# A change to a kernel

A Trainium2 kernel in raw Bass. Each change is traced through the code before it is run; then its result is given, and at the end why.

## The inputs

From the reference program:

~~~python
kernel_name = 'mk_metaformer_d2_conv_nchw512_r4_7f288f'
~~~

The reference program's inputs, by name, type and shape:

~~~text
x: float32 [8, 128, 16, 16]
L0_conv_w_qkv: float32 [384, 128, 1, 1]
L0_conv_w_dw: float32 [384, 1, 5, 5]
L0_conv_w_pw: float32 [384, 8, 1, 1]
L0_conv_w_proj: float32 [128, 256, 1, 1]
L0_conv_bn_gamma: float32 [128]
L0_conv_bn_beta: float32 [128]
L0_conv_bn_mean: float32 [128]
L0_conv_bn_var: float32 [128]
L0_ffn_gate_w: float32 [8, 128]
L0_ffn_w1: float32 [8, 128, 512]
L0_ffn_b1: float32 [8, 512]
L0_ffn_w2: float32 [8, 512, 128]
L0_ffn_b2: float32 [8, 128]
L1_conv_wq: float32 [128, 128]
L1_conv_bq: float32 [128]
L1_conv_wk: float32 [128, 128]
L1_conv_bk: float32 [128]
L1_conv_wv: float32 [128, 128]
L1_conv_bv: float32 [128]
L1_conv_wo: float32 [128, 128]
L1_conv_bo: float32 [128]
L1_ffn_router_w: float32 [16, 128]
L1_ffn_gate_w: float32 [16, 128, 256]
L1_ffn_up_w: float32 [16, 128, 256]
L1_ffn_down_w: float32 [16, 256, 128]
~~~

## The kernel

This version passes the check below. Parts that the changes do not touch are left out, as marked.

~~~python
from contextlib import ExitStack
import concourse.bass as bass
from concourse import mybir
F32 = mybir.dt.float32
F16 = mybir.dt.float16
I32 = mybir.dt.int32
ALU = mybir.AluOpType
ACT = mybir.ActivationFunctionType
AX = mybir.AxisListType
C = 128
B, HW = 8, 16
S = HW * HW
T = B * S
CH = 512
NCH = T // CH
TT = T // 128
# ... lines 17 to 27 left out
CWR = 3
# ... lines 29 to 32 left out
E0, F0 = 8, 512
E1, F1 = 16, 256
# ... lines 35 to 40 left out
UPS, HBUF, BEHIND = 4, 4, 4
EXPERT, BLOCK = 0, 1
NB = 2 * T // 128
# ... lines 44 to 49 left out
P_BANKS = (3, 6)
MASKED = -1e30
TAP = KS * HW + G8
TAP_PARTS = [(GT, GT + GU), (GT + GU, GT + 2 * GU), (GT + 2 * GU, 2 * GT), (2 * GT, 3 * GT), (0, GT)]
def metaformer(nc, x, x_tok, qkv_w, taps_in, late_w, w1, w2, b2, up1, down1, out):
# ... lines 55 to 57 left out
    with ctx:
        def sb(name, shape, dt=F32, own=ctx):
            return own.enter_context(nc.sbuf_tensor(name, shape, dt))
        def sem(name):
            return ctx.enter_context(nc.semaphore(name))
        bank = [ctx.enter_context(nc.psum_tensor(f"bank{i}", [128, CH], F32)) for i in range(8)]
        ident = sb("ident", [128, 128])
        center = sb("center", [128, 128])
        mean_w = sb("mean_w", [128, 1])
        ones = sb("ones", [128, 128])
        before = sb("before", [128, 128], F16)
        ones16 = sb("ones16", [128, 128], F16)
        place_id = sb("place_id", [128, 128, 2 * TT], F16)
# ... lines 71 to 77 stand in the diff
        blk16 = sb("blk16", [128, 128])
        rank = sb("rank", [128, E1])
        eps = sb("eps", [128, 3])
# ... lines 81 to 84 left out
        SM = {n: i for i, n in enumerate(
# ... lines 86 to 89 left out
        bn = sb("bn", [128, 4])
# ... lines 91 to 93 left out
        xs = sb("xs", [128, T])
        wide = sb("wide", [128, 2 * T])
        xn, xc = wide[:, 0:T], wide[:, T:2 * T]
        y_acc = wide
        ln_sq = sb("ln_sq", [128, T])
        ln_r = sb("ln_r", [128, 2, TT])
        tok_ss = sb("tok_ss", [128, TT])
# ... lines 101 to 107 stand in the diff
        hots = sb("hots", [128, 2, E1, TT])
        chosen = sb("chosen", [128, E1, TT], F16)
        tiles_in = sb("tiles_in", [128, 2, 128], F16)
        ends = sb("ends", [128, E1])
        item = sb("item", [128, 5, NI1])
        beyond = sb("beyond", [128, NI1, E1 - 1])
        col_id = sb("col_id", [128, 1])
        rv = sb("rv", [128, 8, TT])
# ... lines 116 to 120 left out
        token = [sb(f"token{r}", [128, NB], I32) for r in range(2)]
        items = [sb(f"items{r}", [1, 2, NI1 + 1], I32) for r in range(2)]
        place_of = sb("place_of", [128, NB], I32)
# ... lines 124 to 172 left out
        bn_step = sem("bn_step")
# ... lines 174 to 185 left out
        att_turned, att_out = sem("att_turned"), sem("att_out")
        proj_mm, x1_ready = sem("proj_mm"), sem("x1_ready")
        rt_chain, rt_diff, rt_exp = sem("rt_chain"), sem("rt_diff"), sem("rt_exp")
        router_mm, router_out = sem("router_mm"), sem("router_out")
        wov_mm, wov_out = sem("wov_mm"), sem("wov_out")
        tok_logits, tok_sqd = sem("tok_logits"), sem("tok_sqd")
        tok_root, tok_scale = sem("tok_root"), sem("tok_scale")
        rt_mask, rt_prefix, rt_place, rt_value = sem("rt_mask"), sem("rt_prefix"), sem("rt_place"), sem("rt_value")
        rt_weights, rt_totals, rt_tiles_in = sem("rt_weights"), sem("rt_totals"), sem("rt_tiles_in")
        acc_zero = sem("acc_zero")
        rt_inverse, rt_table = sem("rt_inverse"), sem("rt_table")
        rows_mm, rows_copied = sem("rows_mm"), sem("rows_copied")
# ... lines 198 to 219 left out
        x3_ready = sem("x3_ready")
# ... lines 221 to 230 left out
        def build_weights(engine, u, i):
# ... lines 232 to 237 left out
            engine.tensor_tensor(
# ... lines 239 to 242 left out
                ALU.mult).then_inc(cw_built[i % 2], 1)
        IN_BOUNDS = "experts are counts of E - 1 comparisons, and a block is an item's number less its expert, kept in range"
# ... lines 245 to 248 left out
        def engine_values(which, table, most):
            return nc.values_load_multi_w_load_instructions(
# ... lines 251 to 263 stand in the diff
            queue.wait_ge(moe[r].scattered, 16 * NB)
            for c in range(NCH):
                queue.dma_start(chunk((xc, ln_sq)[k], c).rearrange("p (t c) -> p t c", c=C),
                                y_dram[r][k * T + c * CH:k * T + (c + 1) * CH, :]
                                .rearrange("(t p) c -> p t c", p=128)).then_inc(y_in[c], 16)
        @block.sync
        def _(sp):
            def x_load(c):
                sp.dma_start(chunk(xs, c), chunk(x, c)).then_inc(x_in, 16)
            def xt_load(c):
                sp.dma_start(chunk(xc, c), chunk(x_tok, c)).then_inc(xt_in[c], 16)
# ... lines 275 to 280 left out
            def rows_store(r):
                for c in range(NCH):
                    sp.wait_ge(rows_copied, TT * r + 4 * c + 4)
                    sp.dma_start(tok_dram[r][c * CH:(c + 1) * CH, :].rearrange("(t p) c -> p t c", p=128),
                                 chunk(ln_sq, c).rearrange("p (t c) -> p t c", c=C)).then_inc(rows_out[r], 16)
# ... lines 286 to 326 left out
        def _(pool):
# ... lines 328 to 347 left out
            for e in range(E1):
                pool.memset(rank[:, e:e + 1], float(E1 - e)).then_inc(tables, 1)
            pool.memset(before[:, :], 1.0).then_inc(tables, 1)
            pool.wait_ge(tables, E1 + 1)
# ... lines 352 to 364 left out
            pool.wait_ge(tables, E1 + 10)
            pool.affine_select(out=end_cols[:, :, :], in_=end_cols[:, :, :], compare_op=ALU.is_gt, fill=0.0,
                               base=TT, pattern=[[-128, 2], [TT, E1]], channel_multiplier=-1).then_inc(tables, 1)
            for c in range(NCH):
                rows = chunk(xc, c).rearrange("p (t c) -> p t c", c=C)
                pool.wait_ge(x_inv, c + 1)
                pool.tensor_tensor(rows, rows, ln_r[:, 1, 4 * c:4 * c + 4].unsqueeze(2).broadcast_to([128, 4, C]),
                                   ALU.mult).then_inc(x_scaled, 1)
            for u in range(len(UNITS)):
# ... lines 374 to 379 left out
                if u == CWR + 1:
                    table(passed[:, :, :], [[128, NI1], [-128, E1 - 1]], 0, 0)
                    pool.wait_ge(tables, E1 + 14)
                    pool.affine_select(out=passed[:, :, :], in_=passed[:, :, :], compare_op=ALU.is_ge, fill=1e6,
                                       base=NB - 1, pattern=[[-1, NI1], [1, E1 - 1]], channel_multiplier=0)\
                        .then_inc(tables, 1)
            def moe_pool(r, E):
                m = moe[r]
# ... lines 388 to 394 stand in the diff
                    pool.indirect_dma_start(
                        out=x_rows[:, j % RING, :], out_offset=None, in_=tok_dram[r],
                        in_offset=bass.IndirectOffsetOnAxis(ap=token[r][:, j:j + 1], axis=0))\
                        .then_inc(gathered[j % RING], 16)
                pool.wait_ge(rt_table, 4 * r + 4)
                for s in range(NB):
# ... lines 401 to 405 left out
            def join(c):
                pool.wait_ge(y_weighed, 4 * c + 4)
                pool.wait_ge(y_added, 4 * c + 4)
                pool.tensor_tensor(chunk(xs, c), chunk(xc, c), chunk(ln_sq, c), ALU.add).then_inc(x_moe, 1)
            def normalise(c):
                inv = ln_r[:, 1, 4 * c:4 * c + 4]
                pool.wait_ge(ln_inv, c + 1)
                pool.tensor_tensor(chunk(xc, c).rearrange("p (t c) -> p t c", c=C),
                                   chunk(xs, c).rearrange("p (t c) -> p t c", c=C),
                                   inv.unsqueeze(2).broadcast_to([128, 4, C]), ALU.mult).then_inc(ln_norm, 1)
# ... lines 416 to 423 left out
        def _(act):
# ... lines 425 to 427 left out
            def ln_root_of(c):
                act.wait_ge(ln_aggr, 4 * c + 4)
                act.activation(ln_r[:, 0, 4 * c:4 * c + 4], x_mv[:, 4 * c:4 * c + 4, 1], ACT.Sqrt, bias=eps[:, 0:1])\
                    .then_inc(ln_root, 1)
# ... lines 432 to 438 left out
            for c in range(NCH):
                tiles = slice(4 * c, 4 * c + 4)
# ... lines 441 to 451 left out
            def kv_copy(h, b):
# ... lines 453 to 458 left out
                src = bank[2 + i % 2][:, :].rearrange("p (j q) -> p j q", j=4)
                act.activation(kvT[:, i % 2, 0:2, 0:128], src[:, 0:2, :], ACT.Relu)
                act.activation(kvT[:, i % 2, 2:4, 0:128], src[:, 2:4, :], ACT.Copy).then_inc(kv_copied, 1)
            def att_copy(h, b):
                i = h * B + b
                act.wait_ge(att_turned, i + 1)
                act.activation(att[h][:, b * S:(b + 1) * S].rearrange("p (y x) -> p x y", x=HW),
                               bank[4 + (i + 1) % 2][:, S:2 * S].rearrange("p (x y) -> p x y", x=HW),
                               ACT.Copy).then_inc(att_out, 1)
            for s in range(GU * len(UNITS)):
                if s == 12:
                    act.wait_ge(w_in, 16)
                    act.activation(bn[:, 0:1], vec("var"), ACT.Sqrt, bias=eps[:, 2:3]).then_inc(bn_step, 1)
# ... lines 472 to 478 left out
                if u == LAST:
# ... lines 480 to 483 left out
                    act.activation(conv_out[:, LAST % 2, i, :], bank[(LAST + i) % 2][:, i * 128:(i + 1) * 128],
                                   ACT.Relu if UNITS[LAST][0] == 0 else ACT.Copy).then_inc(conv_copied, 1)
# ... lines 486 to 488 left out
                elif s % GU == GU - 1:
# ... lines 490 to 492 left out
                    act.activation(conv_out[:, u % 2, :, :], bank[u % 2][:, :].rearrange("p (g n) -> p g n", g=GU),
                                   ACT.Relu if UNITS[u][0] == 0 else ACT.Copy).then_inc(conv_copied, 1)
# ... lines 495 to 500 left out
            for n in range(B + Q_LEAD):
                if n < B:
                    act.activation(q_rows[:, n, :, :].rearrange("p x y -> p (x y)"),
                                   heads_agg[0][:, :, :, n].rearrange("p x y -> p (x y)"), ACT.Copy).then_inc(q_copied, 1)
                if n >= Q_LEAD:
                    att_copy(1, n - Q_LEAD)
            def token_scales(r):
                E = (E0, E1)[r]
# ... lines 509 to 524 stand in the diff
                act.wait_ge(rt_diff, r + 1)
                act.activation(rv[:, 3, :], rv[:, 2, :], ACT.Exp).then_inc(rt_exp, 1)
            def token_rows(r):
# ... lines 528 to 543 stand in the diff
                    item_values(mybir.EngineType.Activation, r, EXPERT, NI, E - 1, es, LOADS * (n + 1))
                    if n < NI:
                        e = es[n]
                        if n >= 3:
                            act.wait_ge(m.up, n - 2)
                        act.activation(w_block[:, n % 3, :], (w_up0, w_up1)[r][:, bass.ds(e * F0, F0)], ACT.Copy).then_inc(m.w, 1)
# ... lines 550 to 573 left out
            def norm_columns(c):
                act.wait_ge(ln_turned, c + 1)
                act.activation(chunk(xn, c), bank[4 + c % 2][:, :], ACT.Copy).then_inc(ln_out, 1)
            def query_key_copy(c):
                for j, (dst, b) in enumerate(((sq_q, "bq"), (sq_k, "bk"))):
                    act.wait_ge(sq_qk_mm, 2 * c + j + 1)
                    act.activation(chunk(dst, c), bank[6 + j][:, :], ACT.Identity, bias=vec(b)).then_inc(sq_qk_out, 1)
# ... lines 581 to 583 left out
            moe_act(0, E0, NI0)
# ... lines 585 to 588 left out
            weigh_first(0, 1)
            ln_root_of(0)
            weigh_first(0, 2)
# ... lines 592 to 602 stand in the diff
                query_key_copy(c)
            for i in range(B + 2):
                if i < B:
                    st = sq_st[:, i % 3, :, :]
                    act.wait_ge(sq_max, i + 1)
                    act.activation(st[:, 1, :], st[:, 0, :], ACT.Copy, scale=-ATT_SCALE).then_inc(sq_nmax, 1)
# ... lines 609 to 615 left out
                if i >= 2:
# ... lines 617 to 620 left out
                    act.activation(sq_pT[:, k % 2, :, :],
                                   bank[P_BANKS[k % 2]][:, :].rearrange("p (m n) -> p m n", m=2),
                                   ACT.Copy).then_inc(sq_copied, 1)
# ... lines 624 to 632 left out
        def _(dve):
# ... lines 634 to 653 left out
            def mask(h, b):
# ... lines 655 to 660 left out
                dve.tensor_scalar(kvm[:, b, 128:128 + NH], blk16[:, 0:128:HD], kv[:, 128:129], None,
                                  ALU.mult).then_inc(kv_masked, 1)
            def divide(h, b):
                i = h * B + b
                nd = bank[nd_bank(i)][:, 0:2 * (128 + NH)].rearrange("p (j n) -> p j n", j=2)
                d0, d1 = den[:, i % 2, 0, :, :], den[:, i % 2, 1, :, :]
                dve.wait_ge(nd_mm, i + 1)
                dve.tensor_scalar(d0, nd[:, :, 128:128 + NH], DIV_EPS, None, ALU.add).then_inc(den_step, 1)
                dve.wait_ge(den_step, 2 * i + 1)
                dve.reciprocal(d1, d0).then_inc(den_step, 1)
                dve.wait_ge(den_step, 2 * i + 2)
                if i >= 2:
                    dve.wait_ge(att_turned, i - 1)
                dve.tensor_tensor(att_rows[:, i % 2, :, :].rearrange("p j (h d) -> p j h d", d=HD),
                                  nd[:, :, 0:128].rearrange("p j (h d) -> p j h d", d=HD),
                                  d1.unsqueeze(3).broadcast_to([128, 2, NH, HD]), ALU.mult)\
                    .then_inc(att_div, 1)
# ... lines 678 to 681 left out
            for s in range(GU * len(UNITS)):
# ... lines 683 to 685 left out
                                      heads_raw[0][:, :, :, :].rearrange("p x y b -> p b (x y)"), 0.0, None, ALU.max)\
                        .then_inc(q_relued, 1)
# ... lines 688 to 700 stand in the diff
                    dve.wait_ge(wov_mm, 1)
                    dve.tensor_tensor(bvo[:, :], bank[7][:, 128:129], vec("bo"), ALU.add)
# ... lines 703 to 709 left out
            dve.wait_ge(bn_step, 1)
            dve.reciprocal(bn[:, 1:2], bn[:, 0:1]).then_inc(bn_step, 1)
            dve.wait_ge(bn_step, 2)
            dve.tensor_tensor(bn[:, 2:3], vec("gamma"), bn[:, 1:2], ALU.mult).then_inc(bn_step, 1)
            dve.wait_ge(bn_step, 3)
            dve.tensor_tensor(bn[:, 3:4], vec("mean"), bn[:, 2:3], ALU.mult).then_inc(bn_step, 1)
            dve.wait_ge(bn_step, 4)
            dve.tensor_tensor(bn[:, 3:4], vec("beta"), bn[:, 3:4], ALU.subtract).then_inc(bn_step, 1)
# ... lines 718 to 733 stand in the diff
                ins.then_inc(rt_chain, 1)
                dve.wait_ge(rt_chain, n_rt[0])
# ... lines 736 to 779 stand in the diff
                step(dve.tensor_tensor(both, both, slot.unsqueeze(1).broadcast_to([128, 2, E, TT]), ALU.mult))
                step(dve.tensor_reduce(slot_i[:, :].rearrange("p (k t) -> p k t", k=2),
                                       both.rearrange("p k e t -> p k t e"), AX.X, ALU.max))
                step(dve.tensor_tensor(slot_parts[:, :, :], slot_i[:, :].unsqueeze(1).broadcast_to([128, 2, 2 * TT]),
                                       low_high[:, :, :], ALU.bitwise_and))
                step(dve.tensor_copy(place[:, :, :, :].rearrange("p h k t -> p h (k t)"), slot_parts[:, :, :]))
                def pairs(t, n):
                    return t.rearrange("p k t -> p (k t)").unsqueeze(1).broadcast_to([128, n, 2 * TT])
                step(dve.tensor_tensor(block_hot[:, 0:NB, :], block_id[:, :, :], pairs(place[:, 1, :, :], NB),
                                       ALU.is_equal))
                dve.tensor_tensor(block_val[:, 0:NB, :], block_hot[:, 0:NB, :], pairs(pair_id[:, :, :], NB),
                                  ALU.mult).then_inc(rt_value, 1)
                for k in range(2):
                    dve.tensor_tensor(place_hot[:, :, k * TT:(k + 1) * TT], place_id[:, :, k * TT:(k + 1) * TT],
                                      place[:, 0, k, :].unsqueeze(1).broadcast_to([128, 128, TT]),
                                      ALU.is_equal).then_inc(rt_place, 1)
                step(dve.tensor_copy(ends[:, 0:E], prefix[:, 256:256 + E]))
                NI = item_count(E)
                gone = beyond[:, 0:NI, 0:E - 1]
# ... lines 799 to 813 stand in the diff
                gone = beyond[:, 0:NI, 0:E - 1]
                e_f, b_f, first, count, mask = (item[:, i, 0:NI] for i in range(5))
                end_at = ends[:, 0:E - 1].unsqueeze(1).broadcast_to([128, NI, E - 1])
                step(dve.tensor_scalar(first, b_f, 128.0, col_id[:, :], ALU.mult, ALU.add))
                step(dve.tensor_tensor(gone, end_at, first.unsqueeze(2).broadcast_to([128, NI, E - 1]), ALU.is_le))
                step(dve.tensor_reduce(count, gone, AX.X, ALU.add))
                step(dve.tensor_tensor(mask, count, e_f, ALU.is_equal))
            def pair_weights(r):
# ... lines 822 to 825 left out
                dve.tensor_tensor(pair_w[:, 1, :], ex, pair_w[:, 0, :], ALU.mult).then_inc(rt_weights, 1)
            def moe_vector(r, E, NI, w_up):
# ... lines 828 to 830 left out
                dve.wait_ge(rt_table, 4 * (r + 1))
                place = []
                dve.wait_ge(acc_zero, r + 1)
                for n in range(NI + BEHIND):
# ... lines 835 to 839 left out
                    if 0 <= n - 1 < NI:
                        j = n - 1
                        if r == 0:
# ... lines 843 to 845 left out
                            dve.tensor_tensor(h_in[:, j % HBUF, :].rearrange("p (k s) -> p k s", k=M0),
                                              bank[2 + j % UPS][:, :].rearrange("p (k s) -> p k s", k=M0),
                                              wT[:, W_SM, bass.ds((place[j] & (E - 1)) * M0 + B1ROW, M0)].unsqueeze(2)
                                              .broadcast_to([128, M0, 128]), ALU.add).then_inc(m.h_in, 1)
                        else:
# ... lines 851 to 853 left out
                            dve.tensor_tensor(h_cols[:, j % HBUF, 0:F1], h_in[:, j % HBUF, 0:F1],
                                              bank[2 + j % UPS][:, F1:2 * F1], ALU.mult).then_inc(m.h_in, 1)
# ... lines 856 to 872 left out
            def moe_sum(r, c):
                dve.wait_ge(y_in[c], 32 * (r + 1))
                dve.wait_ge(y_turned, NCH * r + c + 1)
                for i in range(4 * c, 4 * c + 4):
                    rows = slice(i * 128, (i + 1) * 128)
                    dve.scalar_tensor_tensor(out=ln_sq[:, rows], in0=ln_sq[:, rows], scalar=pair_w[:, 1, i:i + 1],
                                             in1=bank[c][:, (i % 4) * 128:(i % 4 + 1) * 128],
                                             op0=ALU.mult, op1=ALU.add).then_inc(y_added, 1)
            def join_last(c):
                dve.wait_ge(y_weighed, TT + 4 * c + 4)
                dve.wait_ge(y_added, TT + 4 * c + 4)
                dve.tensor_tensor(chunk(xs, c), chunk(xc, c), chunk(ln_sq, c), ALU.add).then_inc(x_moe, 1)
            def ln_stats_of(c):
                dve.wait_ge(x_moe, c + 1)
                for i in range(4 * c, 4 * c + 4):
                    dve.bn_stats(x_stat[:, i, :], xs[:, i * 128:(i + 1) * 128]).then_inc(ln_stats, 1)
# ... lines 889 to 893 left out
                dve.reciprocal(ln_r[:, 1, 4 * c:4 * c + 4], ln_r[:, 0, 4 * c:4 * c + 4]).then_inc(ln_inv, 1)
            def value_rows(c):
# ... lines 896 to 913 stand in the diff
                    dve.tensor_reduce(sq_st[:, i % 3, 0, :], bank[i % 3][:, :].rearrange("p (j m) -> p j m", j=2),
                                      AX.X, ALU.max).then_inc(sq_max, 1)
                if i == 0:
                    value_rows(3)
                if 1 <= i <= B:
# ... lines 919 to 925 left out
                    for j in range(2):
                        dve.tensor_scalar(sq_pn[:, k % 2, j, :], sq_p[:, k % 3, j, :],
                                          st[:, 3, j:j + 1], None, ALU.mult).then_inc(sq_norm, 1)
                if 3 <= i < B + 3:
                    k = i - 3
# ... lines 931 to 936 stand in the diff
            for c in range(NCH + 1):
                if c < NCH:
# ... lines 939 to 942 left out
        def _(pe):
            pe.wait_ge(norm_consts, 9)
            def keep_clock(b, n):
                for _ in range(n):
                    pe.matmul(bank[b][:, :], ident[:, :], ones[:, :].unsqueeze(1).broadcast_to([128, 4, 128]),
                              start=True, stop=True)
            def turn_norm(c):
# ... lines 950 to 952 left out
                for i in range(4 * c, 4 * c + 4):
                    mm = pe.transpose(bank[4 + c % 2][:, (i % 4) * 128:(i % 4 + 1) * 128],
                                      xc[:, i * 128:(i + 1) * 128], ident[:, :])
                mm.then_inc(ln_turned, 1)
# ... lines 957 to 964 left out
            def turn_x(c):
# ... lines 966 to 968 left out
                for i in range(4 * c, 4 * c + 4):
                    mm = pe.transpose(bank[4 + c % 2][:, (i % 4) * 128:(i % 4 + 1) * 128],
                                      xc[:, i * 128:(i + 1) * 128], ident[:, :])
                mm.then_inc(x_turned, 1)
# ... lines 973 to 982 left out
            def turn_kv(h, b):
# ... lines 984 to 986 left out
                for j in range(4):
                    kv = (heads_raw, heads_agg)[h][1 + j // 2]
                    mm = pe.transpose(bank[2 + i % 2][:, j * 128:(j + 1) * 128],
                                      kv[:, (j % 2) * 8:(j % 2) * 8 + 8, :, b], ident[:, :])
                mm.then_inc(kv_turned, 1)
            def kv_product(h, b):
# ... lines 993 to 998 left out
                for j in range(2):
                    mm = pe.matmul(bank[4 + i % 2][:, 0:129], kvT[:, i % 2, j, 0:128],
                                   kvT[:, i % 2, 2 + j, 0:129], start=(j == 0), stop=(j == 1))
                mm.then_inc(kv_mm, 1)
            def num_den(h, b):
# ... lines 1004 to 1014 left out
                for j in range(2):
                    mm = pe.matmul(bank[nd_bank(i)][:, j * n:(j + 1) * n],
# ... lines 1017 to 1019 left out
            def turn_rows(h, b):
# ... lines 1021 to 1025 left out
                for j in range(2):
                    mm = pe.transpose(bank[4 + (i + 1) % 2][:, S + j * 128:S + (j + 1) * 128],
# ... lines 1028 to 1030 left out
            for s in range(GU * len(UNITS)):
# ... lines 1032 to 1042 left out
                if s == 12:
                    pe.wait_ge(q_relued, 1)
                    pe.wait_ge(router_out, 1)
# ... lines 1046 to 1067 left out
                for k in (2, 1, 3, 0, 4):
                    y0, y1 = max(0, EDGE - k), min(HW, HW + EDGE - k)
                    mm = pe.matmul(bank[b][:, i * 128 + y0 * B:i * 128 + y1 * B], cw[:, u % CWR, i, k, :],
                                   cmap[:, t, v * GU + i, (y0 + k - EDGE) * B:(y1 + k - EDGE) * B],
                                   start=(k == EDGE), stop=(k == 4))
                if i == GU - 1 or u == LAST:
                    mm.then_inc(conv_mm, 1)
            pe.wait_ge(att_out, B)
            pe.wait_ge(kv_copied, 2 * B)
            for c in (2, 1, 0):
                if c < 2:
                    pe.wait_ge(conv_copied, LAST + GU - c)
# ... lines 1080 to 1098 stand in the diff
                    if c == 3:
                        pe.wait_ge(att_div, 2 * B - 2)
                        pe.matmul(bank[c][:, :], wT[:, W_P0, :], chunk(att[0], c), start=True, stop=False)
                    pe.wait_ge(att_out, B + 2 * c + 2)
                    pe.matmul(bank[c][:, :], wT[:, W_P1, :], chunk(att[1], c), start=False, stop=True)\
# ... lines 1104 to 1114 stand in the diff
                                   start=True, stop=True)
                mm.then_inc(rt_totals, 1)
                pe.matmul(slot[:, 0:TT * E], before[:, :], chosen[:, 0:E, :].rearrange("p e t -> p (e t)"),
# ... lines 1118 to 1123 left out
                for h in range(nh):
                    mm = pe.matmul(slot[:, 256:256 + E], tiles_in[:, h, :], end_cols[:, h, 0:E],
                                   start=(h == 0), stop=(h == nh - 1))
                mm.then_inc(rt_prefix, 1)
                pe.wait_ge(rt_value, r + 1)
                for i in range(2 * TT):
                    if i % TT == 0:
                        pe.wait_ge(rt_place, 2 * r + i // TT + 1)
                    mm = pe.matmul(totals[:, 0:NB], place_hot[:, :, i], block_val[:, 0:NB, i],
                                   start=(i == 0), stop=(i == 2 * TT - 1))
                mm.then_inc(rt_inverse, 1)
                pe.wait_ge(rows_copied, TT * (r + 1))
                keep_clock(2, 2)
            def moe_tensor(r, E, NI, w_down):
# ... lines 1138 to 1144 stand in the diff
                for n in range(NI + BEHIND):
                    item_values(mybir.EngineType.PE, r, BLOCK, NI, (NB - 1) * C + E - 1, place,
                                LOADS * (n + PE_FIRST))
                    if 0 <= n - 1 < NI:
                        j = n - 1
                        pe.wait_ge(m.w, j + 1)
                        pe.wait_ge(m.x_copied, min(j + 1, NB))
                        if j >= UPS:
                            pe.wait_ge(m.h_in, j - UPS + 1)
                        for i in range(UP // 128):
                            mm = pe.matmul(bank[2 + j % UPS][:, i * 128:(i + 1) * 128],
# ... lines 1156 to 1158 left out
                        mm.then_inc(m.up, 1)
                    for k in range(turned_by(n - 1) if n else 0, turned_by(n)):
                        pe.wait_ge(gathered[k % RING], 16 * ((r * NB + k) // RING) + 16)
# ... lines 1162 to 1164 left out
                    if n >= BEHIND:
# ... lines 1166 to 1170 left out
                        for i in range(K):
                            mm = pe.matmul(bank[6 + j % 2][:, 0:C], h_cols[:, j % HBUF, i * 128:(i + 1) * 128],
                                           w_down[:, bass.ds(ej * (K * C) + i * C, C)],
                                           start=(i == 0), stop=(i == K - 1))
                        mm.then_inc(m.down, 1)
            def turn_residual():
                for i in range(TT):
                    mm = pe.transpose(bank[i // 4][:, (i % 4) * 128:(i % 4 + 1) * 128],
                                      xs[:, i * 128:(i + 1) * 128], ident[:, :])
                    if i % 4 == 3:
                        mm.then_inc(y_turned, 1)
# ... lines 1182 to 1188 stand in the diff
                    if c >= 1:
                        pe.wait_ge(sq_qk_out, 2 * (c - 1) + j + 1)
                    pe.matmul(bank[6 + j][:, :], wT[:, W_AQ + j, :], chunk(xn, c),
                              start=True, stop=True).then_inc(sq_qk_mm, 1)
            def values(c):
                for i in range(4 * c, 4 * c + 4):
                    mm = pe.matmul(bank[c][:, (i % 4) * 128:(i % 4 + 1) * 128], xn[:, i * 128:(i + 1) * 128],
                                   wT[:, W_AV, :], start=True, stop=True)
                mm.then_inc(sq_v_mm, 1)
            def scores(b):
# ... lines 1199 to 1203 left out
                for j in range(2):
                    mm = pe.matmul(bank[b % 3][:, j * S:(j + 1) * S],
                                   sq_q[:, b * S + j * 128:b * S + (j + 1) * 128],
                                   sq_k[:, b * S:(b + 1) * S], start=True, stop=True)
                mm.then_inc(sq_s, 1)
            def turn_p(b):
# ... lines 1210 to 1214 left out
                for j in range(2):
                    for m in range(2):
                        mm = pe.transpose(bank[P_BANKS[b % 2]][:, m * S + j * 128:m * S + (j + 1) * 128],
                                          sq_pn[:, b % 2, j, m * 128:(m + 1) * 128], ident[:, :])
                mm.then_inc(sq_turned, 1)
            def weigh_v(b):
                if b >= 2:
                    pe.wait_ge(x3_ready, b - 1)
# ... lines 1223 to 1226 left out
                for m in range(2):
                    mm = pe.matmul(bank[4 + b % 2][:, 0:S], sq_vT[:, 2 * b + m, :], sq_pT[:, b % 2, m, :],
                                   start=False, stop=(m == 1))
                mm.then_inc(sq_mm, 1)
# ... lines 1231 to 1238 left out
            for i in range(B + 3):
                if 1 <= i < B:
                    scores(i)
                if 2 <= i < B + 2:
# ... lines 1243 to 1250 stand in the diff
_INS = ['x', 'L0_conv_w_qkv', 'L0_conv_w_dw', 'L0_conv_w_pw', 'L0_conv_w_proj', 'L0_conv_bn_gamma',
        'L0_conv_bn_beta', 'L0_conv_bn_mean', 'L0_conv_bn_var', 'L0_ffn_gate_w', 'L0_ffn_w1', 'L0_ffn_b1',
# ... lines 1253 to 1255 left out
def _laid_out(np, x, w_qkv, w_dw, w_pw, w_proj, bn_gamma, bn_beta, bn_mean, bn_var, gate_w, w1, b1, w2, b2,
              wq, bq, wk, bk, wv, bv, wo, bo, router_w, gate_ws, up_ws, down_ws):
    x_c = x.transpose(1, 0, 2, 3).reshape(C, T)
# ... lines 1259 to 1298 left out
~~~

## The check

Each version is built for the chip and then run in the instruction-level simulator with its race detector on. The run must end, and the outputs must be finite and agree with the reference within bounds. A version can fail by a data race, a semaphore race, a deadlock, NaN or inf, wrong values, a read of memory that it has not written, or a refusal by the build. The simulator fills memory that was never written with NaN and refuses most reads of bytes that still belong to an earlier tile.

## Change 1, to the kernel above

~~~diff
--- before.py
+++ after.py
@@ -71,7 +71,7 @@
         block_id = sb("block_id", [128, NB, 2 * TT], F16)
         low_high = sb("low_high", [128, 2, 2 * TT], I32)
         pair_id = sb("pair_id", [128, 2, TT], F16)
-        tok_w = sb("tok_w", [128, 2, C + E1])
+        tok_w = sb("tok_w", [128, 2, E1])
         end_cols = sb("end_cols", [128, 2, E1], F16)
         item_id = sb("item_id", [128, NI1])
         passed = sb("passed", [128, NI1, E1 - 1])
@@ -101,7 +101,6 @@
         tok_std = sb("tok_std", [128, TT])
         x_stat = sb("x_stat", [128, TT, 6])
         x_mv = sb("x_mv", [128, TT, 2])
-        tok_lg = sb("tok_lg", [128, TT, E1])
         tok_inv = sb("tok_inv", [128, TT])
         att = [xc, ln_sq]
         rt = [sb(f"rt{i}", [128, TT, E1]) for i in range(3)]
@@ -251,13 +250,12 @@
                 table, engines=(which,), min_val=0, max_val=most,
                 skip_runtime_bounds_check_because=IN_BOUNDS)[1]
         HEAD_BANKS = ((0, 1, 2, 3), (7, 5, 4, 6), (2, 3, 7, 5))
-        ROW_BANKS = ((0, 1, 6, 2, 7, 3), (7, 2, 3, 6, 4, 5))
+        ROW_BANKS = ((0, 1, 2, 3), (2, 3, 6, 4))
+        LOGIT_BANKS = (4, 7)
         SLOT_BANKS = ((4, 5), (0, 1))
         Q_LEAD = 4
         def row_tile(r, i):
-            n = C + (E0, E1)[r]
-            return bank[ROW_BANKS[r][i // 3]][:, (i % 3) * n:(i % 3 + 1) * n]
-        ROW_GROUPS = [range(3 * g, min(3 * g + 3, TT)) for g in range(6)]
+            return bank[ROW_BANKS[r][i // 4]][:, (i % 4) * 128:(i % 4 + 1) * 128]
         def chunk(t, c, n=CH):
             return t[:, c * n:(c + 1) * n]
         def y_load(queue, r, k):
@@ -388,7 +386,7 @@
                 pool.wait_ge((x1_ready, x3_ready)[r], (NCH, B)[r])
                 pool.memset(y_acc[:, :], 0.0).then_inc(acc_zero, 1)
                 pool.wait_ge(rows_out[r], 16 * NCH)
-                pool.wait_ge(rt_table, 4 * r + 3)
+                pool.wait_ge(rt_table, 4 * r + 1)
                 for j in range(NB):
                     if j >= RING:
                         pool.wait_ge(m.turned, j - RING + 1)
@@ -509,16 +507,16 @@
                 load_table(ACT.Sqrt)
                 def squares(tiles):
                     for i in tiles:
-                        act.activation(ln_sq[:, i * 128:(i + 1) * 128], row_tile(r, i)[:, 0:C], ACT.Square,
+                        act.activation(ln_sq[:, i * 128:(i + 1) * 128], row_tile(r, i), ACT.Square,
                                        accum_out=tok_ss[:, i:i + 1]).then_inc(tok_sqd, 1)
                 def roots(h):
                     act.wait_ge(tok_sqd, TT * r + 8 * h + 8)
                     act.activation(tok_std[:, 8 * h:8 * h + 8], tok_ss[:, 8 * h:8 * h + 8], ACT.Sqrt,
                                    scale=1.0 / C, bias=eps[:, 1:2]).then_inc(tok_root, 1)
-                for g, tiles in enumerate(ROW_GROUPS):
-                    act.wait_ge(tok_logits, 6 * r + g + 1)
-                    squares(tiles)
-                    if g == 3:
+                for g in range(4):
+                    act.wait_ge(rows_mm, 4 * r + g + 1)
+                    squares(range(4 * g, 4 * g + 4))
+                    if g == 1:
                         roots(0)
                 roots(1)
             def router_exp(r):
@@ -528,16 +526,16 @@
                 for i in range(TT):
                     if i == 0:
                         act.wait_ge(tok_scale, r + 1)
-                    act.activation(ln_sq[:, i * 128:(i + 1) * 128], row_tile(r, i)[:, 0:C], ACT.Copy,
+                    act.activation(ln_sq[:, i * 128:(i + 1) * 128], row_tile(r, i), ACT.Copy,
                                    scale=tok_inv[:, i:i + 1]).then_inc(rows_copied, 1)
             def moe_act(r, E, NI):
                 m = moe[r]
                 if r == 0:
                     act.wait_ge(moe_w[0], 48)
-                    act.wait_ge(rt_table, 1)
+                    act.wait_ge(rt_table, 2)
                 else:
                     act.wait_ge(moe_w[1], 16 * 2 * W1_LOADS)
-                    act.wait_ge(rt_table, 5)
+                    act.wait_ge(rt_table, 6)
                 load_table((ACT.Gelu_apprx_tanh, ACT.Silu)[r])
                 es = []
                 for n in range(NI + 1):
@@ -592,11 +590,11 @@
             weigh_first(0, 3)
             norm_columns(0)
             ln_root_of(1)
+            ln_root_of(2)
             query_key_copy(0)
-            ln_root_of(2)
+            ln_root_of(3)
             norm_columns(1)
             query_key_copy(1)
-            ln_root_of(3)
             load_table(ACT.Exp)
             for c in (2, 3):
                 norm_columns(c)
@@ -688,13 +686,11 @@
                 if s == 11:
                     dve.wait_ge(w_in, 16)
                     dve.wait_ge(router_mm, 1)
-                    dve.tensor_copy(tok_w[:, 0, C:C + E0], bank[7][:, 0:E0])
-                    dve.tensor_copy(tok_w[:, 1, C:C + E1], bank[7][:, E0:E0 + E1])
+                    dve.tensor_copy(tok_w[:, 0, 0:E0], bank[7][:, 0:E0])
+                    dve.tensor_copy(tok_w[:, 1, 0:E1], bank[7][:, E0:E0 + E1])
                     dve.tensor_copy(wT[:, W_AQ:W_AK + 1, :],
                                     bank[7][:, 128:384].rearrange("p (j q) -> p j q", j=2))
                     dve.tensor_copy(wT[:, W_AV, :], bank[7][:, 384:512]).then_inc(router_out, 1)
-                    for i in range(2):
-                        dve.tensor_copy(tok_w[:, i, 0:C], center[:, :]).then_inc(router_out, 1)
                 if s % 2 == 1 and s // GU + CWR - 1 < len(UNITS):
                     build_weights(dve, s // GU + CWR - 1, s % GU)
                 if s == 14:
@@ -718,16 +714,6 @@
             dve.wait_ge(bn_step, 5)
             dve.wait_ge(x_in, 16 * NCH)
             dve.tensor_scalar(xs[:, :], xs[:, :], bn[:, 3:4], None, ALU.add).then_inc(bn_step, 1)
-            for n in range(B + 6):
-                if n >= 7 and n % 2 == 1:
-                    c = (n - 7) // 2
-                    dve.wait_ge(proj_mm, c + 1)
-                    if c == 0:
-                        dve.wait_ge(bn_step, 6)
-                    dve.scalar_tensor_tensor(out=chunk(xs, c), in0=bank[c][:, :], scalar=bn[:, 2:3],
-                                             in1=chunk(xs, c), op0=ALU.mult, op1=ALU.add).then_inc(x1_ready, 1)
-                if n < B:
-                    divide(1, n)
             n_rt = [0]
             def step(ins):
                 n_rt[0] += 1
@@ -736,44 +722,47 @@
             def token_inverse(r):
                 dve.wait_ge(tok_root, 2 * r + 2)
                 dve.reciprocal(tok_inv[:, :], tok_std[:, :]).then_inc(tok_scale, 1)
-            def router(r, E):
-                l2, eq, sc = (t[:, :, 0:E] for t in rt)
-                oh1, oh2 = (hots[:, k, 0:E, :].rearrange("p e t -> p t e") for k in range(2))
-                lg = tok_lg[:, :, 0:E]
-                m1, d = rv[:, 0, :], rv[:, 2, :]
-                mx = rv[:, 4, :]
+            def choice_views(r, E, a, b):
+                l2, eq, sc = (t[:, a:b, 0:E] for t in rt)
+                oh1, oh2 = (hots[:, k, 0:E, a:b].rearrange("p e t -> p t e") for k in range(2))
+                m1, d, mx = (rv[:, k, a:b] for k in (0, 2, 4))
+                rk = rank[:, 0:E].unsqueeze(1).broadcast_to([128, b - a, E])
                 def per_e(v):
-                    return v.unsqueeze(2).broadcast_to([128, TT, E])
-                rk = rank[:, 0:E].unsqueeze(1).broadcast_to([128, TT, E])
-                for g, tiles in enumerate(ROW_GROUPS):
-                    a, n = tiles[0], len(tiles)
-                    dve.wait_ge(rows_mm, 6 * r + g + 1)
-                    src = bank[ROW_BANKS[r][g]][:, 0:n * (C + E)].rearrange("p (t q) -> p t q", t=n)
-                    dve.tensor_copy(tok_lg[:, a:a + n, 0:E], src[:, :, C:C + E]).then_inc(tok_logits, 1)
-                dve.wait_ge(tok_logits, 6 * (r + 1))
+                    return v.unsqueeze(2).broadcast_to([128, b - a, E])
+                return l2, eq, sc, oh1, oh2, m1, d, mx, rk, per_e
+            def first_choice(r, E, a, b):
+                l2, eq, sc, oh1, oh2, m1, d, mx, rk, per_e = choice_views(r, E, a, b)
+                lg = bank[LOGIT_BANKS[r]][:, a * E:b * E].rearrange("p (t e) -> p t e", e=E)
+                dve.wait_ge(tok_logits, (b // 4, NCH + b // 2)[r])
+                step(dve.tensor_reduce(m1, lg, AX.X, ALU.max))
+                step(dve.tensor_tensor(eq, lg, per_e(m1), ALU.subtract))
                 if r == 0:
                     dve.wait_ge(tables, 15 + E1)
-                step(dve.tensor_reduce(m1, lg, AX.X, ALU.max))
-                step(dve.tensor_tensor(eq, lg, per_e(m1), ALU.subtract))
-                for oh in (oh1, oh2):
-                    if oh is oh2:
-                        step(dve.scalar_tensor_tensor(out=l2, in0=oh1, scalar=MASKED, in1=eq,
-                                                      op0=ALU.mult, op1=ALU.add))
-                        step(dve.tensor_reduce(d, l2, AX.X, ALU.max))
-                        step(dve.tensor_tensor(l2, l2, per_e(d), ALU.subtract))
-                    step(dve.scalar_tensor_tensor(out=sc, in0=(eq if oh is oh1 else l2), scalar=0.0, in1=rk,
-                                                  op0=ALU.is_ge, op1=ALU.mult))
-                    step(dve.tensor_reduce(mx, sc, AX.X, ALU.max))
-                    step(dve.tensor_tensor(oh, sc, per_e(mx), ALU.is_equal))
-                dve.tensor_tensor(chosen[:, 0:E, :], hots[:, 0, 0:E, :], hots[:, 1, 0:E, :], ALU.add).then_inc(rt_mask, 1)
-                token_inverse(r)
-                dve.wait_ge(tok_scale, r + 1)
-                dve.tensor_tensor(d, d, tok_inv[:, :], ALU.mult).then_inc(rt_diff, 1)
+                step(dve.scalar_tensor_tensor(out=sc, in0=eq, scalar=0.0, in1=rk, op0=ALU.is_ge, op1=ALU.mult))
+                step(dve.tensor_reduce(mx, sc, AX.X, ALU.max))
+                step(dve.tensor_tensor(oh1, sc, per_e(mx), ALU.is_equal))
+            def second_choice(r, E, a, b):
+                l2, eq, sc, oh1, oh2, m1, d, mx, rk, per_e = choice_views(r, E, a, b)
+                step(dve.scalar_tensor_tensor(out=l2, in0=oh1, scalar=MASKED, in1=eq, op0=ALU.mult, op1=ALU.add))
+                step(dve.tensor_reduce(d, l2, AX.X, ALU.max))
+                step(dve.tensor_tensor(l2, l2, per_e(d), ALU.subtract))
+                step(dve.scalar_tensor_tensor(out=sc, in0=l2, scalar=0.0, in1=rk, op0=ALU.is_ge, op1=ALU.mult))
+                step(dve.tensor_reduce(mx, sc, AX.X, ALU.max))
+                step(dve.tensor_tensor(oh2, sc, per_e(mx), ALU.is_equal))
+                dve.tensor_tensor(chosen[:, 0:E, a:b], hots[:, 0, 0:E, a:b], hots[:, 1, 0:E, a:b], ALU.add)\
+                    .then_inc(rt_mask, 1)
+            def router(r, E):
+                first_choice(r, E, TT // 2, TT)
+                second_choice(r, E, TT // 2, TT)
+                d = rv[:, 2, :]
                 nh = TT * E // 128
                 totals, prefix = (bank[b] for b in SLOT_BANKS[r])
                 dve.wait_ge(rt_totals, r + 1)
                 dve.tensor_copy(tiles_in[:, 0:nh, :], totals[:, 0:nh * 128].rearrange("p (h q) -> p h q", h=nh))\
                     .then_inc(rt_tiles_in, 1)
+                token_inverse(r)
+                dve.wait_ge(tok_scale, r + 1)
+                dve.tensor_tensor(d, d, tok_inv[:, :], ALU.mult).then_inc(rt_diff, 1)
                 dve.wait_ge(rt_prefix, r + 1)
                 slot = prefix[:, 0:TT * E].rearrange("p (e t) -> p e t", e=E)
                 both = hots[:, :, 0:E, :]
@@ -799,15 +788,15 @@
                 e_f, b_f, first, count, mask = (item[:, i, 0:NI] for i in range(5))
                 end_at = ends[:, 0:E - 1].unsqueeze(1).broadcast_to([128, NI, E - 1])
                 step(dve.tensor_tensor(gone, end_at, passed[:, 0:NI, 0:E - 1], ALU.is_lt))
+                dve.wait_ge(rt_inverse, r + 1)
+                step(dve.tensor_copy(place_of[:, :], totals[:, 0:NB]))
+                dve.tensor_scalar(token[r][:, :], place_of[:, :], T - 1, None, ALU.bitwise_and).then_inc(rt_table, 1)
                 step(dve.tensor_reduce(e_f, gone, AX.X, ALU.add))
                 dve.tensor_copy(items[r][:, EXPERT, 0:NI], item[0:1, 0, 0:NI]).then_inc(rt_table, 1)
                 step(dve.tensor_tensor(b_f, item_id[:, 0:NI], e_f, ALU.subtract))
                 step(dve.tensor_scalar(item[0:1, 2, 0:NI], item[0:1, 1, 0:NI], float(NB - 1), 128.0, ALU.min, ALU.mult))
                 dve.tensor_tensor(items[r][:, BLOCK, 0:NI], item[0:1, 2, 0:NI], item[0:1, 0, 0:NI], ALU.add)\
                     .then_inc(rt_table, 1)
-                dve.wait_ge(rt_inverse, r + 1)
-                step(dve.tensor_copy(place_of[:, :], totals[:, 0:NB]))
-                dve.tensor_scalar(token[r][:, :], place_of[:, :], T - 1, None, ALU.bitwise_and).then_inc(rt_table, 1)
                 dve.tensor_scalar(dest[r][:, :], place_of[:, :], 2 * T - 1, None, ALU.bitwise_and).then_inc(rt_table, 1)
             def item_masks(r, E):
                 NI = item_count(E)
@@ -896,18 +885,32 @@
                 dve.wait_ge(sq_v_mm, c + 1)
                 dve.tensor_copy(sq_vT[:, 4 * c:4 * c + 4, :],
                                 bank[c][:, :].rearrange("p (j q) -> p j q", j=4)).then_inc(sq_v_out, 1)
+            for n in range(B + 6):
+                if n >= 7 and n % 2 == 1:
+                    c = (n - 7) // 2
+                    dve.wait_ge(proj_mm, c + 1)
+                    if c == 0:
+                        dve.wait_ge(bn_step, 6)
+                    dve.scalar_tensor_tensor(out=chunk(xs, c), in0=bank[c][:, :], scalar=bn[:, 2:3],
+                                             in1=chunk(xs, c), op0=ALU.mult, op1=ALU.add).then_inc(x1_ready, 1)
+                    if c == 1:
+                        first_choice(0, E0, 0, TT // 2)
+                    if c == 2:
+                        second_choice(0, E0, 0, TT // 2)
+                if n < B:
+                    divide(1, n)
             router(0, E0)
             moe_vector(0, E0, NI0, w_up0)
             dve.wait_ge(rt_weights, 1)
-            for c in range(NCH + 2):
+            for c in range(NCH + 1):
                 if c < NCH:
                     moe_sum(0, c)
                 if 1 <= c <= NCH:
                     ln_stats_of(c - 1)
-                if c >= 3:
-                    value_rows(c - 3)
                 if 1 <= c <= NCH:
                     ln_inverse(c - 1)
+            for c in range(NCH - 1):
+                value_rows(c)
             for i in range(B + 3):
                 if i < B:
                     dve.wait_ge(sq_s, i + 1)
@@ -931,6 +934,10 @@
                     image = xs[:, k * S:(k + 1) * S]
                     dve.wait_ge(sq_mm, k + 1)
                     dve.tensor_scalar(image, bank[4 + k % 2][:, 0:S], bvo[:, :], None, ALU.add).then_inc(x3_ready, 1)
+                if i == B - 1:
+                    first_choice(1, E1, 0, TT // 2)
+                if i == B:
+                    second_choice(1, E1, 0, TT // 2)
             router(1, E1)
             moe_vector(1, E1, NI1, w_up1)
             dve.wait_ge(rt_weights, 2)
@@ -1080,19 +1087,27 @@
                 pe.matmul(bank[c][:, :], wT[:, W_P0, :], chunk(att[0], c), start=True, stop=False)
             for i in range(2):
                 pe.wait_ge(conv_sent[i], CONV_SENT[i])
+            def token_logits(r, a, b):
+                E = (E0, E1)[r]
+                pe.wait_ge((x1_ready, x3_ready)[r], b // (4, 2)[r])
+                for i in range(a, b):
+                    mm = pe.matmul(bank[LOGIT_BANKS[r]][:, i * E:(i + 1) * E], xs[:, i * 128:(i + 1) * 128],
+                                   tok_w[:, r, 0:E], start=True, stop=True)
+                mm.then_inc(tok_logits, 1)
             def token_rows(r, g):
-                pe.wait_ge((x1_ready, x3_ready)[r], ROW_GROUPS[g][-1] // (4, 2)[r] + 1)
-                for i in ROW_GROUPS[g]:
-                    mm = pe.matmul(row_tile(r, i), xs[:, i * 128:(i + 1) * 128], tok_w[:, r, 0:C + (E0, E1)[r]],
-                                   start=True, stop=True)
+                for i in range(4 * g, 4 * g + 4):
+                    mm = pe.matmul(row_tile(r, i), xs[:, i * 128:(i + 1) * 128], center[:, :], start=True, stop=True)
                 mm.then_inc(rows_mm, 1)
-            pe.wait_ge(router_out, 3)
+            pe.wait_ge(router_out, 1)
             for n in range(B + 4):
                 if n < B:
                     num_den(1, n)
                 if 2 <= n < B + 2:
                     turn_rows(1, n - 2)
+                if n == B + 1:
+                    token_logits(0, 0, 4)
                 if n == B + 2:
+                    token_logits(0, 4, 8)
                     token_rows(0, 0)
                 if n >= 5 and n % 2 == 1:
                     c = (n - 5) // 2
@@ -1104,11 +1119,19 @@
                         .then_inc(proj_mm, 1)
             def slots(r, E):
                 totals, slot = (bank[b] for b in SLOT_BANKS[r])
-                for g in range(1, 6):
-                    token_rows(r, g)
-                keep_clock(SLOT_BANKS[r][0], 2)
+                if r == 0:
+                    token_logits(0, 8, 12)
+                    token_rows(0, 1)
+                    token_logits(0, 12, 16)
+                else:
+                    token_logits(1, 14, 16)
+                    token_rows(1, 0)
+                    token_rows(1, 1)
+                token_rows(r, 2)
+                token_rows(r, 3)
+                keep_clock(SLOT_BANKS[r][1], 2)
                 nh = TT * E // 128
-                pe.wait_ge(rt_mask, r + 1)
+                pe.wait_ge(rt_mask, 2 * r + 2)
                 for h in range(nh):
                     mm = pe.matmul(totals[:, h * 128:(h + 1) * 128],
                                    chosen[:, 8 * h:8 * h + 8, :].rearrange("p e t -> p (e t)"), ones16[:, :],
@@ -1138,7 +1161,7 @@
                 m = moe[r]
                 K = (M0, 2)[r]
                 UP = (F0, 2 * F1)[r]
-                pe.wait_ge(rt_table, 4 * r + 2)
+                pe.wait_ge(rt_table, 4 * r + 3)
                 pe.wait_ge(moe_w[r], 16 * (3, 2 * W1_LOADS)[r])
                 pe.wait_ge(rows_copied, TT * (r + 1))
                 place = []
@@ -1182,7 +1205,7 @@
             slots(0, E0)
             moe_tensor(0, E0, NI0, w_down0)
             turn_residual()
-            keep_clock(4, 4)
+            keep_clock(4, 20)
             def queries_keys(c):
                 pe.wait_ge(ln_out, c + 1)
                 for j in range(2):
@@ -1243,8 +1266,8 @@
                     turn_p(i - 2)
                 if 3 <= i < B + 3:
                     weigh_v(i - 3)
-                if i == B + 2:
-                    token_rows(1, 0)
+                if i >= 4:
+                    token_logits(1, 2 * i - 8, 2 * i - 6)
             slots(1, E1)
             moe_tensor(1, E1, NI1, w_down1)
             turn_residual()
~~~

### Trace

1. Hunks in order.
- `tok_w` shrinks to `[128, 2, E1]`, and `tok_lg` is removed.
- `ROW_BANKS` becomes four full banks per round. `LOGIT_BANKS = (4, 7)` is new, and `row_tile` uses 128 columns.
- Pool waits `rt_table` 4r+1 for the token table.
- ACT squares wait on `rows_mm`, four groups of four tiles. `roots(0)` follows g=1. `moe_act` waits `rt_table` 2/6.
- `ln_root_of(2)` and `ln_root_of(3)` move earlier.
- DVE drops the copies of `center` into `tok_w`. The x1 and divide loop moves below the helper definitions.
- The router splits into `first_choice` and `second_choice` over tile halves. `token_inverse` moves after `rt_tiles_in`.
- The order of `rt_table` increments becomes token, EXPERT, BLOCK, dest.
- `value_rows(0..2)` moves after the statistics loop. Round 1 choices start at i=7 and i=8.
- PE gains `token_logits`. `token_rows` uses `center`. `router_out` waits 1, `rt_mask` 2r+2, `rt_table` 4r+3. `keep_clock` changes its bank and count.

2. `rt_table`. In round 0 the DVE increments are token=1, EXPERT=2, BLOCK=3, dest=4. Pool gathers wait 1, ACT reads EXPERT after 2, PE reads BLOCK after 3, and scatters and DVE wait 4. Round 1 gives 5, 6, 7, 8 against 5, 6, 7, 8. `place_of` is copied through `step`, which waits for completion before `token` reads it. Counts match.

3. `tok_w`. E0=8 and E1=16 columns are written from bank 7. The last of those DVE copies raises `router_out` to 1. PE reads `tok_w[:, r, 0:E]` and takes centering from `center[:, :]` itself. No reader of the old column range C.. remains in the printed lines.

4. `tok_logits` counts. Round 0 calls are (0,4), (4,8), (8,12), (12,16), so 1..4. `first_choice` waits 8//4=2 and 16//4=4. In round 1, i=4..10 gives seven increments and `slots` gives the eighth, total 12. The waits are 4+8//2=8 and 4+16//2=12. They match. `rt_mask` gets two increments per round, values 2 and 4, and PE waits 2 and 4.

5. Does round 0 deadlock? PE n=9 waits `x1_ready` 1. DVE gives it at n=7 after `proj_mm` 1, issued at PE n=5. PE n=10 waits `x1_ready` 2, given at DVE n=9 from `proj_mm` 2 (PE n=7). DVE then waits `tok_logits` 2, which PE issues at n=10. All divides through n=7 are already issued. PE n=11 issues projection 3 and then `slots`. `token_logits(0,8,12)` waits `x1_ready` 3, issued by DVE at n=11 once `first_choice` has ended. No cycle.

6. Does the moved `token_inverse` block anything? It needs `tok_root` 2, which needs only `rows_mm` 4. PE issues all rows before waiting on `rt_mask`. ACT later waits `tok_scale` and `rt_diff`, and in `router` DVE needs nothing from ACT beyond the roots. PE waits `rows_copied` only at the end of `slots`. This closes in both rounds.

7. Row banks in round 0: 0, 1, 2, 3. Tile group 0 goes to bank 0 after `x1_ready` 2, so DVE has finished reading bank 0. Group 1 follows `x1_ready` 3; groups 2 and 3 follow 4. Round 1 uses banks 2, 3, 6, 4 after `x3_ready` 8, which follows score reduction, P copies and the last image. `keep_clock` uses bank 5 in round 0 and bank 1 in round 1, both free: `att_out` 16 was awaited by projection 3, and the DVE and ACT reads of image 7's scores precede `x3_ready` 8.

8. Logit bank 4 against the slots. `totals` in round 0 is also bank 4. PE writes it only after `rt_mask` 2; by then every `lg` read has been waited for by `step`. Between halves, PE writes tiles 8..11 into bank 4 after `x1_ready` 3, and DVE issued that after the first-half reads. Ordered.

9. Logit bank 4 against attention. `turn_rows(1, 7)` runs at PE n=9 with i=15: `bank[4 + (i + 1) % 2]` is bank 4, columns 256:512. Its `att_turned` 16 releases ACT `att_copy(1, 7)`, which reads bank 4 in all partitions. The next PE lines are `if n == B + 1: token_logits(0, 0, 4)`, writing bank 4 columns 0:32. Is the write held until the ACT read ends? Its only wait is `x1_ready` >= 1. DVE raised that at n=7 before `divide(1, 7)`, hence before the transpose. `att_out` 16 is first awaited for c=3: B+2c+2=16, at n=11. The c=2 projection at n=9 awaits 14 and comes after the logits anyway. At n=10 `token_logits(0, 4, 8)` waits only `x1_ready` 2, which does not depend on `att_out` 16 either. The columns are disjoint, but the Trainium skill's PSUM page makes TensorE write against ScalarE read on one bank and quadrant a collision, disjoint columns included. Nothing orders the pair.

10. Logit bank 7 in round 1. DVE at i=7 issues x3 for k=4, so `x3_ready` becomes 5. It then runs `first_choice(1, E1, 0, 8)`, reading bank 7 columns 0:128 in two instructions. PE at i=8 runs `token_logits(1, 8, 10)`, which waits 10//2=5 and writes bank 7 columns 128:160. Do the preceding PE calls delay it? `turn_p(6)` needs normalisation 6, which DVE did at i=7 before x3. `weigh_v(5)` prints a wait of `x3_ready` 4. Its other waits are left out, but P copy 5 by ACT does not come from the DVE choice steps. So the PE write may coincide with the DVE read of the same bank. This is a second unordered pair, from the printed lines.

11. LayerNorm order. ACT `ln_root_of(2)` and `(3)` wait `ln_aggr` 12 and 16. DVE produces these from its sum and statistics loop, which no longer contains `value_rows`, so no PE dependence remains in it. `query_key_copy(0)` merely comes later, and PE waits for `sq_qk_out` without blocking DVE statistics. `value_rows(0..2)` wait `sq_v_mm` 1..3 afterwards and `value_rows(3)` stays at i=0. Part of the pool order is left out; nothing printed forms a cycle.

12. Early squares into `ln_sq`, which is `att[1]`. Group 0 writes chunk 0 after `rows_mm` 1 at PE n=10. Projection 0 read chunk 0 at n=5, and matmuls complete in order. Projection 3 reads chunk 3, untouched until `rows_mm` 4. Closed by PE order.

13. Weighing. Counts, table order and data flow give correct values with no cycle. What remains is two bank sharings with disjoint columns: bank 4 between `att_copy(1, 7)` and `token_logits(0, 0, 4)`, met first, and bank 7 between `first_choice(1, ...)` and `token_logits(1, 8, 10)`. Neither has an ordering wait in the printed lines. The expected result is a PSUM bank conflict at bank 4; the doubt is whether the detector's granularity and the actual timing expose it.

Verdict before the run: it fails with a data race (chance of passing: 38 in 100).

### Result

The version failed with a data race.

~~~text
PsumBankConflict: PSUM bank conflict (core 0): Activation READ(bank4) and the earlier PE WRITE(bank4) both use PSUM bank 4, partitions 0-31, and nothing orders them: the earlier instruction is PE instruction #443 and engine Activation is only synchronized with PE instructions through #439.
Prior Instruction I-5942 :  PE Matmult out=[dt.float32@bank4_set+24:[[512, 128], [1, 8]]] in=[dt.float32@tok_w_set:[[32, 128], [1, 8]], dt.float32@xs_set+384:[[2048, 128], [1, 128]]] start_tensor_calc=True stop_tensor_calc=True tile_size=(128, 128) tile_position=(0, 0)  update:S[tok_logits]++1
Current Instruction I-1088 : ACT Activation wait:S[att_turned]>=16 out=[dt.float32@ln_sq_set+1792:[[2048, 128], [1, 16], [16, 16]]] in=[dt.float32@bank4_set+256:[[512, 128], [1, 256]], 0, 1, 0] func=ActivationFunctionType.Copy  update:S[att_out]++1
~~~

## Trying a fix

Step 9 found this: PE #443, `token_logits(0, 0, 4)` writing bank 4, is unordered with ACT I-1088, `att_copy(1, 7)`, which PE must await through `att_out` 16. Step 10's bank 7 pair is mended too: `x3_ready` 6 follows `first_choice(1, E1, 0, TT // 2)`.

~~~diff
--- before.py
+++ after.py
@@ -1106,4 +1106,5 @@
                     turn_rows(1, n - 2)
                 if n == B + 1:
+                    pe.wait_ge(att_out, 2 * B)
                     token_logits(0, 0, 4)
                 if n == B + 2:
@@ -1268,4 +1269,6 @@
                     weigh_v(i - 3)
                 if i >= 4:
+                    if i == B:
+                        pe.wait_ge(x3_ready, B - 2)
                     token_logits(1, 2 * i - 8, 2 * i - 6)
             slots(1, E1)
~~~

`att_out` reaches 16 from transposes PE issued earlier at n=9, so the wait can end and closes bank 4. In round 1, `x3_ready` 6 comes at DVE i=8 from `weigh_v(5)`, which PE issues before the new wait, and every bank 7 read of the first half precedes it. The risk is a cycle through left-out softmax waits, or another bank or buffer conflict hidden by the first; neither shows in the printed lines. Chance of passing: 80 in 100.

The patched version passed the check.

The run confirms both waits together, in the simulator and not on a chip. The `att_out` wait cures bank 4 and adds no cycle. The `x3_ready` wait was not tested alone, so the bank 7 fault is not proven; that wait also holds PE for image 5's add. Given up are the overlap of the early logits with `att_copy(1, 7)` and projection 2's start on `att_out` 14. The logits stay early and the split choices stay.

## Why change 1 failed

The PSUM page of the Trainium skill decides the case: two engines on one bank and quadrant need an order, even at disjoint columns.

Before the change, round 0 wrote its row tiles into banks 0, 1, 6, 2, 7 and 3. Bank 4 was next written in `slots`, after projection 3's wait.

On a chip, accesses that overlap in time give `PSUM_COLLISION`, status 1004 and wrong data for the colliding reads.

The trace in hindsight. Step 9 decided it, and the result bears it out.

Step 11 is false in "no PE dependence remains in it": `moe_sum` still waits `y_turned`, at 1 to 4 in round 0, which PE increments in `turn_residual`. That work precedes the values, so no cycle follows. Step 11 also leaned on pool order that is left out. Step 6 is false in that PE waits `rows_copied` only at the end of `slots`: `moe_tensor` waits for the same count again, which is already reached there, so its conclusion stands.

Step 10's pair on bank 7 was not reached by the failing run. The patched version orders it at i = 8 by `x3_ready` 6, which DVE raises after `first_choice(1, E1, 0, TT // 2)`.

The failing run did not test the no-deadlock steps beyond bank 4. The pass of the patched version does: with two more waits on PE, it still ends.

To carry over. When a matmul is moved earlier into a PSUM bank that another engine still reads, find what orders the write after that read wherever the two share a quadrant: a PE wait on the read's own completion, or on something that follows it, as `x3_ready` 6 does here. Disjoint columns, or a semaphore raised before the read's own producer, do not order the pair.
